# Moving the zeroing of the stacked Q/K buffers into its own schedule step

A Trainium2 kernel in raw Bass, reviewed for correctness before it was run.

## The reference

~~~python
import numpy as np
import jax
import jax.numpy as jnp
def _softmax(x, axis=-1):
    return jax.nn.softmax(x, axis=axis)
def _gelu(x):
    return jax.nn.gelu(x, approximate=True)
def _silu(x):
    return jax.nn.silu(x)
def _sigmoid(x):
    return jax.nn.sigmoid(x)
def _layernorm(x, axis=-1, eps=1e-05):
    m = jnp.mean(x, axis=axis, keepdims=True)
    v = jnp.var(x, axis=axis, keepdims=True)
    return (x - m) / jnp.sqrt(v + eps)
def _scatter_add(tgt, idx, src, axis=0):
    return tgt.at[idx].add(src)
def _segment_sum(src, seg, n):
    return jax.ops.segment_sum(src, seg, n)
kernel_name = 'mk_seq_preln_d2_jaxref_r8_98706d'
def setup_inputs(seed: int=0):
    np.random.seed(seed)
    _w = jnp.asarray
    def _L0_attn_setup():
        import jax, jax.numpy as jnp
        import numpy as np
        EMBED_DIM = 128
        NUM_HEADS = 16
        EFF_HEADS = NUM_HEADS // 2
        HEAD_DIM = EMBED_DIM // NUM_HEADS
        LAMBDA_INIT = 0.8
        B, N = (2, 256)
        key = jax.random.key(seed)
        ks = jax.random.split(key, 14)
        s = 0.02
        return {'x': jax.random.normal(ks[0], (B, N, EMBED_DIM), dtype=jnp.float32), 'Wq': jax.random.normal(ks[1], (EMBED_DIM, EMBED_DIM), dtype=jnp.float32) * s, 'bq': jnp.zeros((EMBED_DIM,), dtype=jnp.float32), 'Wk': jax.random.normal(ks[2], (EMBED_DIM, EMBED_DIM), dtype=jnp.float32) * s, 'bk': jnp.zeros((EMBED_DIM,), dtype=jnp.float32), 'Wv': jax.random.normal(ks[3], (EMBED_DIM, EMBED_DIM), dtype=jnp.float32) * s, 'bv': jnp.zeros((EMBED_DIM,), dtype=jnp.float32), 'Wp': jax.random.normal(ks[4], (EMBED_DIM, EMBED_DIM), dtype=jnp.float32) * s, 'bp': jnp.zeros((EMBED_DIM,), dtype=jnp.float32), 'lambda_q1': jax.random.normal(ks[5], (EFF_HEADS, 1, HEAD_DIM), dtype=jnp.float32) * s, 'lambda_k1': jax.random.normal(ks[6], (EFF_HEADS, 1, HEAD_DIM), dtype=jnp.float32) * s, 'lambda_q2': jax.random.normal(ks[7], (EFF_HEADS, 1, HEAD_DIM), dtype=jnp.float32) * s, 'lambda_k2': jax.random.normal(ks[8], (EFF_HEADS, 1, HEAD_DIM), dtype=jnp.float32) * s}
    _L0_attn_in = _L0_attn_setup()
    def _L0_ffn_setup():
        import jax, jax.numpy as jnp
        import numpy as np
        import math
        DMODEL = 128
        DFF = 512
        NUM_EXPERTS = 8
        TOPK = 2
        CAP_FACTOR = 1.25
        EPS = 1.1920929e-07
        def _trunc_normal(key, shape, fan_in, scale=1.0):
            std = scale * (1.0 / fan_in) ** 0.5
            return jax.random.truncated_normal(key, -2.0, 2.0, shape, jnp.float32) * std
        key = jax.random.key(seed)
        ks = jax.random.split(key, 5)
        return {'x': jax.random.normal(ks[0], (2, 256, DMODEL), jnp.float32), 'router_weight': _trunc_normal(ks[1], (NUM_EXPERTS, DMODEL), DMODEL), 'ff_pre_act_weight': _trunc_normal(ks[2], (NUM_EXPERTS, DFF, DMODEL), DMODEL), 'gate_weight': _trunc_normal(ks[3], (NUM_EXPERTS, DFF, DMODEL), DMODEL), 'ff_post_act_weight': _trunc_normal(ks[4], (NUM_EXPERTS, DMODEL, DFF), DFF)}
    _L0_ffn_in = _L0_ffn_setup()
    def _L1_attn_setup():
        import jax, jax.numpy as jnp
        import numpy as np
        D_MODEL = 128
        NUM_HEADS = 16
        D_HEAD = 64
        N_CTX = 256
        BATCH = 4
        NEG_INF = -10000000000.0
        key = jax.random.key(seed)
        k1, k2, k3, k4, k5 = jax.random.split(key, 5)
        s = 1.0 / np.sqrt(D_MODEL).astype(np.float32)
        x = jax.random.normal(k1, (BATCH, N_CTX, D_MODEL), dtype=jnp.float32)
        W_K = jax.random.normal(k2, (NUM_HEADS, D_HEAD, D_MODEL), dtype=jnp.float32) * s
        W_Q = jax.random.normal(k3, (NUM_HEADS, D_HEAD, D_MODEL), dtype=jnp.float32) * s
        W_V = jax.random.normal(k4, (NUM_HEADS, D_HEAD, D_MODEL), dtype=jnp.float32) * s
        W_O = jax.random.normal(k5, (D_MODEL, NUM_HEADS * D_HEAD), dtype=jnp.float32) * s
        return {'x': x, 'W_K': W_K, 'W_Q': W_Q, 'W_V': W_V, 'W_O': W_O}
    _L1_attn_in = _L1_attn_setup()
    def _L1_ffn_setup():
        import jax, jax.numpy as jnp
        import numpy as np
        K = 4
        ROUTED_SCALING = 1.0
        NORM_TOPK = True
        def _gate(hidden_states, router_w, router_bias):
            logits = jnp.einsum('bsh,he->bse', hidden_states, router_w).astype(jnp.float32)
            scores = jax.nn.softmax(logits, axis=-1)
            corrected = scores + router_bias
            _, top_k_indices = jax.lax.top_k(corrected, K)
            top_k_weights = jnp.take_along_axis(scores, top_k_indices, axis=-1)
            if NORM_TOPK:
                top_k_weights = top_k_weights / (top_k_weights.sum(-1, keepdims=True) + 1e-20)
            top_k_weights = top_k_weights * ROUTED_SCALING
            return (top_k_weights.astype(hidden_states.dtype), top_k_indices)
        key = jax.random.key(seed)
        ks = jax.random.split(key, 9)
        B, S, H, E, I, IS = (2, 128, 128, 8, 64, 256)
        sc = 0.02
        return {'hidden_states': jax.random.normal(ks[0], (B, S, H), jnp.float32), 'router_w': jax.random.normal(ks[1], (H, E), jnp.float32) * sc, 'router_bias': jnp.zeros((), jnp.float32), 'gate_w': jax.random.normal(ks[2], (E, H, I), jnp.float32) * sc, 'up_w': jax.random.normal(ks[3], (E, H, I), jnp.float32) * sc, 'down_w': jax.random.normal(ks[4], (E, I, H), jnp.float32) * sc, 's_gate_w': jax.random.normal(ks[5], (H, IS), jnp.float32) * sc, 's_up_w': jax.random.normal(ks[6], (H, IS), jnp.float32) * sc, 's_down_w': jax.random.normal(ks[7], (IS, H), jnp.float32) * sc}
    _L1_ffn_in = _L1_ffn_setup()
    _d = {'L0_attn_x': _L0_attn_in['x'], 'L0_attn_Wq': _L0_attn_in['Wq'], 'L0_attn_bq': _L0_attn_in['bq'], 'L0_attn_Wk': _L0_attn_in['Wk'], 'L0_attn_bk': _L0_attn_in['bk'], 'L0_attn_Wv': _L0_attn_in['Wv'], 'L0_attn_bv': _L0_attn_in['bv'], 'L0_attn_Wp': _L0_attn_in['Wp'], 'L0_attn_bp': _L0_attn_in['bp'], 'L0_attn_lambda_q1': _L0_attn_in['lambda_q1'], 'L0_attn_lambda_k1': _L0_attn_in['lambda_k1'], 'L0_attn_lambda_q2': _L0_attn_in['lambda_q2'], 'L0_attn_lambda_k2': _L0_attn_in['lambda_k2'], 'L0_ffn_router_weight': _L0_ffn_in['router_weight'], 'L0_ffn_ff_pre_act_weight': _L0_ffn_in['ff_pre_act_weight'], 'L0_ffn_gate_weight': _L0_ffn_in['gate_weight'], 'L0_ffn_ff_post_act_weight': _L0_ffn_in['ff_post_act_weight'], 'L1_attn_W_K': _L1_attn_in['W_K'], 'L1_attn_W_Q': _L1_attn_in['W_Q'], 'L1_attn_W_V': _L1_attn_in['W_V'], 'L1_attn_W_O': _L1_attn_in['W_O'], 'L1_ffn_router_w': _L1_ffn_in['router_w'], 'L1_ffn_router_bias': _L1_ffn_in['router_bias'], 'L1_ffn_gate_w': _L1_ffn_in['gate_w'], 'L1_ffn_up_w': _L1_ffn_in['up_w'], 'L1_ffn_down_w': _L1_ffn_in['down_w'], 'L1_ffn_s_gate_w': _L1_ffn_in['s_gate_w'], 'L1_ffn_s_up_w': _L1_ffn_in['s_up_w'], 'L1_ffn_s_down_w': _L1_ffn_in['s_down_w']}
    _x0 = _d['L0_attn_x']
    _d['L0_attn_x'] = jax.random.normal(jax.random.fold_in(jax.random.key(seed), 1), (8, 512, 128), dtype=_x0.dtype)
    del _x0
    return _d
def reference(L0_attn_x, L0_attn_Wq, L0_attn_bq, L0_attn_Wk, L0_attn_bk, L0_attn_Wv, L0_attn_bv, L0_attn_Wp, L0_attn_bp, L0_attn_lambda_q1, L0_attn_lambda_k1, L0_attn_lambda_q2, L0_attn_lambda_k2, L0_ffn_router_weight, L0_ffn_ff_pre_act_weight, L0_ffn_gate_weight, L0_ffn_ff_post_act_weight, L1_attn_W_K, L1_attn_W_Q, L1_attn_W_V, L1_attn_W_O, L1_ffn_router_w, L1_ffn_router_bias, L1_ffn_gate_w, L1_ffn_up_w, L1_ffn_down_w, L1_ffn_s_gate_w, L1_ffn_s_up_w, L1_ffn_s_down_w):
    def _L0_attn_ref(x, Wq, bq, Wk, bk, Wv, bv, Wp, bp, lambda_q1, lambda_k1, lambda_q2, lambda_k2):
        import jax, jax.numpy as jnp
        import numpy as np
        EMBED_DIM = 128
        NUM_HEADS = 16
        EFF_HEADS = NUM_HEADS // 2
        HEAD_DIM = EMBED_DIM // NUM_HEADS
        LAMBDA_INIT = 0.8
        B, N = (2, 256)
        Bb, Nn, C = x.shape
        H, H2, hd = (NUM_HEADS, EFF_HEADS, HEAD_DIM)
        scale = hd ** (-0.5)
        q = (x @ Wq.T + bq).reshape(Bb, Nn, H, hd).transpose(0, 2, 1, 3)
        k = (x @ Wk.T + bk).reshape(Bb, Nn, H, hd).transpose(0, 2, 1, 3)
        v = (x @ Wv.T + bv).reshape(Bb, Nn, H, hd).transpose(0, 2, 1, 3)
        q1, q2 = (q[:, :H2], q[:, H2:])
        k1, k2 = (k[:, :H2], k[:, H2:])
        v1, v2 = (v[:, :H2], v[:, H2:])
        l1 = jnp.exp(jnp.minimum((lambda_q1 * lambda_k1).sum((-1, -2)), 5.0))
        l2 = jnp.exp(jnp.minimum((lambda_q2 * lambda_k2).sum((-1, -2)), 5.0))
        lv = (l1 - l2 + LAMBDA_INIT).mean()
        a1 = jax.nn.softmax(jnp.einsum('bhnd,bhmd->bhnm', q1, k1) * scale, axis=-1)
        x1 = jnp.einsum('bhnm,bhmd->bhnd', a1, v1).transpose(0, 2, 1, 3).reshape(Bb, Nn, C // 2)
        a2 = jax.nn.softmax(jnp.einsum('bhnd,bhmd->bhnm', q2, k2) * scale, axis=-1)
        x2 = jnp.einsum('bhnm,bhmd->bhnd', a2, v2).transpose(0, 2, 1, 3).reshape(Bb, Nn, C // 2)
        out = jnp.concatenate([x1 - lv * x2, x2], axis=-1) @ Wp.T + bp
        return out
    def _L0_ffn_ref(x, router_weight, ff_pre_act_weight, gate_weight, ff_post_act_weight):
        import jax, jax.numpy as jnp
        import numpy as np
        import math
        DMODEL = 128
        DFF = 512
        NUM_EXPERTS = 8
        TOPK = 2
        CAP_FACTOR = 1.25
        EPS = 1.1920929e-07
        def _trunc_normal(key, shape, fan_in, scale=1.0):
            std = scale * (1.0 / fan_in) ** 0.5
            return jax.random.truncated_normal(key, -2.0, 2.0, shape, jnp.float32) * std
        orig_shape = x.shape
        h = x.reshape(-1, DMODEL)
        T = h.shape[0]
        logits = jnp.einsum('th,eh->te', h, router_weight)
        probs = jax.nn.softmax(logits.astype(jnp.float32), axis=-1)
        topk_probs, selected = jax.lax.top_k(probs, TOPK)
        topk_probs = topk_probs / jnp.maximum(topk_probs.sum(-1, keepdims=True), EPS)
        flat_tokens = jnp.repeat(jnp.arange(T), TOPK)
        flat_experts = selected.reshape(-1)
        flat_weights = topk_probs.reshape(-1)
        A = T * TOPK
        capacity = max(1, math.ceil(CAP_FACTOR * A / NUM_EXPERTS))
        weight_order = jnp.argsort(-flat_weights, stable=True)
        grouped_order = jnp.argsort(flat_experts[weight_order], stable=True)
        sort_order = weight_order[grouped_order]
        se = flat_experts[sort_order]
        st = flat_tokens[sort_order]
        sw = flat_weights[sort_order]
        counts = jnp.bincount(se, length=NUM_EXPERTS)
        offsets = jnp.cumsum(counts) - counts
        slot = jnp.arange(A) - offsets[se]
        keep = slot < capacity
        sw = jnp.where(keep, sw, 0.0)
        token_wsum = jnp.zeros(T, jnp.float32).at[st].add(sw)
        kept_w = sw / jnp.maximum(token_wsum[st], EPS)
        FC = NUM_EXPERTS * capacity
        dispatch = jnp.where(keep, se * capacity + slot, FC)
        expert_inputs = jnp.zeros((FC + 1, DMODEL), x.dtype).at[dispatch].set(h[st])
        expert_inputs = expert_inputs[:FC].reshape(NUM_EXPERTS, capacity, DMODEL)
        pre = jnp.einsum('ech,edh->ecd', expert_inputs, ff_pre_act_weight)
        gate = jnp.einsum('ech,edh->ecd', expert_inputs, gate_weight)
        expert_out = jnp.einsum('ecd,ehd->ech', pre * jax.nn.silu(gate), ff_post_act_weight)
        eo_flat = jnp.concatenate([expert_out.reshape(FC, DMODEL), jnp.zeros((1, DMODEL), x.dtype)], axis=0)
        updates = eo_flat[dispatch] * kept_w.astype(x.dtype)[:, None]
        out = jnp.zeros((T, DMODEL), x.dtype).at[st].add(updates)
        return out.reshape(orig_shape)
    def _L1_attn_ref(x, W_K, W_Q, W_V, W_O):
        import jax, jax.numpy as jnp
        import numpy as np
        D_MODEL = 128
        NUM_HEADS = 16
        D_HEAD = 64
        N_CTX = 256
        BATCH = 4
        NEG_INF = -10000000000.0
        b, q_len, d_model = x.shape
        d_head = W_K.shape[1]
        K = jnp.einsum('bpd,ihd->biph', x, W_K)
        Q = jnp.einsum('bpd,ihd->biph', x, W_Q)
        V = jnp.einsum('bpd,ihd->biph', x, W_V)
        scores = jnp.einsum('biph,biqh->biqp', K, Q)
        mask = jnp.tril(jnp.ones((q_len, q_len), dtype=bool))
        scores = jnp.where(mask[None, None, :, :], scores, NEG_INF)
        attn = jax.nn.softmax(scores / np.sqrt(d_head).astype(np.float32), axis=-1)
        z = jnp.einsum('biph,biqp->biqh', V, attn)
        z_flat = jnp.transpose(z, (0, 2, 1, 3)).reshape(b, q_len, -1)
        out = jnp.einsum('bqf,df->bqd', z_flat, W_O)
        return out
    def _L1_ffn_ref(hidden_states, router_w, router_bias, gate_w, up_w, down_w, s_gate_w, s_up_w, s_down_w):
        import jax, jax.numpy as jnp
        import numpy as np
        K = 4
        ROUTED_SCALING = 1.0
        NORM_TOPK = True
        def _gate(hidden_states, router_w, router_bias):
            logits = jnp.einsum('bsh,he->bse', hidden_states, router_w).astype(jnp.float32)
            scores = jax.nn.softmax(logits, axis=-1)
            corrected = scores + router_bias
            _, top_k_indices = jax.lax.top_k(corrected, K)
            top_k_weights = jnp.take_along_axis(scores, top_k_indices, axis=-1)
            if NORM_TOPK:
                top_k_weights = top_k_weights / (top_k_weights.sum(-1, keepdims=True) + 1e-20)
            top_k_weights = top_k_weights * ROUTED_SCALING
            return (top_k_weights.astype(hidden_states.dtype), top_k_indices)
        B, S, H = hidden_states.shape
        tk_w, tk_i = _gate(hidden_states, router_w, router_bias)
        hf = hidden_states.reshape(-1, H)
        tk_w = tk_w.reshape(-1, K)
        tk_i = tk_i.reshape(-1, K)
        gate_all = jnp.einsum('nh,ehi->nei', hf, gate_w)
        up_all = jnp.einsum('nh,ehi->nei', hf, up_w)
        act = jax.nn.silu(gate_all) * up_all
        down_all = jnp.einsum('nei,eih->neh', act, down_w)
        sel = jnp.take_along_axis(down_all, tk_i[:, :, None], axis=1)
        routed = (sel * tk_w[:, :, None]).sum(axis=1).reshape(B, S, H)
        g = jnp.einsum('bsh,hm->bsm', hidden_states, s_gate_w)
        u = jnp.einsum('bsh,hm->bsm', hidden_states, s_up_w)
        shared = jnp.einsum('bsm,mh->bsh', jax.nn.silu(g) * u, s_down_w)
        return routed + shared
    x = L0_attn_x
    x = x + _L0_attn_ref(_layernorm(x, axis=-1), L0_attn_Wq, L0_attn_bq, L0_attn_Wk, L0_attn_bk, L0_attn_Wv, L0_attn_bv, L0_attn_Wp, L0_attn_bp, L0_attn_lambda_q1, L0_attn_lambda_k1, L0_attn_lambda_q2, L0_attn_lambda_k2)
    x = x + _L0_ffn_ref(_layernorm(x, axis=-1), L0_ffn_router_weight, L0_ffn_ff_pre_act_weight, L0_ffn_gate_weight, L0_ffn_ff_post_act_weight)
    x = x + _L1_attn_ref(_layernorm(x, axis=-1), L1_attn_W_K, L1_attn_W_Q, L1_attn_W_V, L1_attn_W_O)
    x = x + _L1_ffn_ref(_layernorm(x, axis=-1), L1_ffn_router_w, L1_ffn_router_bias, L1_ffn_gate_w, L1_ffn_up_w, L1_ffn_down_w, L1_ffn_s_gate_w, L1_ffn_s_up_w, L1_ffn_s_down_w)
    return x
_drawn_inputs = setup_inputs
def setup_inputs(seed=0):
    import zlib
    import numpy as np
    out = dict(_drawn_inputs(seed))
    spreads = {'L0_attn_bq': (0.0, 0.8),
     'L0_attn_bk': (0.0, 2.0),
     'L0_attn_bv': (0.0, 0.1),
     'L0_attn_bp': (0.0, 0.1)}
    factors = {'L0_attn_Wq': 8.0,
     'L0_attn_Wk': 8.0,
     'L0_attn_Wv': 4.94,
     'L0_attn_lambda_q1': 64.0,
     'L0_attn_lambda_k1': 37.723,
     'L0_attn_lambda_q2': 27.385,
     'L0_attn_lambda_k2': 29.596,
     'L1_ffn_router_w': 8.0,
     'L1_ffn_gate_w': 8.0,
     'L1_ffn_up_w': 8.0,
     'L1_ffn_down_w': 8.0,
     'L1_ffn_s_gate_w': 8.0,
     'L1_ffn_s_up_w': 8.0,
     'L1_ffn_s_down_w': 8.0}
    for name, (base, spread) in spreads.items():
        noise = np.random.default_rng([zlib.crc32(name.encode()), seed]).standard_normal(out[name].shape)
        drawn = base * np.exp(spread * noise) if base else spread * noise
        out[name] = jnp.asarray(drawn.astype(out[name].dtype))
    for name, factor in factors.items():
        out[name] = (out[name] * factor).astype(out[name].dtype)
    return out
~~~

## The kernel before

This version deadlocked:

~~~text
DeadlockException: Deadlock detected!
simulate(): machine quiescent with 17 timeline(s) still parked — deadlock:
  core 0 I-10154: parked on SemWait { wait: SyncWait { sync_type: semaphore, id: 107, ant_name: Some("consts"), wait_mode: sem_ge_imm, wait_value: Some(13), wait_reg: None }, receive_overhead_ns: 4 }
  core 0 I-14069: parked on SemWait { wait: SyncWait { sync_type: semaphore, id: 120, ant_name: Some("scores"), wait_mode: sem_ge_imm, wait_value: Some(1), wait_reg: None }, receive_overhead_ns: 7 }
  core 0 I-14071: parked on DeviceAcquire { device: Engine { engine: DVE, component: WAIT_STAGE }, role: OTHER, parts: DeviceParts { mask: 65535, mode: 0 } }
  core 0 I-14073: parked on DeviceAcquire { device: Engine { engine: DVE, component: WAIT_STAGE }, role: OTHER, parts: DeviceParts { mask: 65535, mode: 0 } }
  core 0 I-14075: parked on DeviceAcquire { device: Engine { engine: DVE, component: WAIT_STAGE }, role: OTHER, parts: DeviceParts { mask: 65535, mode: 0 } }
  core 0 I-14077: parked on DeviceAcquire { device: Engine { engine: DVE, component: WAIT_STAGE }, role: OTHER, parts: DeviceParts { mask: 65535, mode: 0 } }
  core 0 I-14079: parked on DeviceAcquire { device: Engine { engine: DVE, component: WAIT_STAGE }, role: OTHER, parts: DeviceParts { mask: 65535, mode: 0 } }
  core 0 I-14081: parked on DeviceAcquire { device: Engine { engine: DVE, component: WAIT_STAGE }, role: OTHER, parts: DeviceParts { mask: 65535, mode: 0 } }
[cut]
~~~

Parts that the change does not touch are left out, as marked.

~~~python
from collections import Counter
import numpy as np
import concourse.bass as bass
from concourse import mybir
from concourse.alu_op_type import AluOpType as ALU
F32 = mybir.dt.float32
F32R = mybir.dt.float32r
BF16 = mybir.dt.bfloat16
I32 = mybir.dt.int32
U32 = mybir.dt.uint32
ACT = mybir.ActivationFunctionType
AX = mybir.AxisListType
NB = 8
NT = 32
E = 8
CAP = 1280
LIST = (3584, 512)
CH = (256, 128)
NCH = (35, 15)
ROWS = (NCH[0] * CH[0], NCH[1] * CH[1])
PASSES = [(h, n) for h in range(2) for n in range(NCH[h])]
NP_ = len(PASSES)
EPS = 1.1920929e-07
LN_EPS = 1e-5
NEG = -1e10
NG = 4 * NB
AR1_AT = 16512
NPT = 8
NWS = 4
NGR = 4
NP = 8
UNITS = [(b, r, qb) for b in range(NB) for r in range(8) for qb in (3, 0, 2, 1)]
NU = len(UNITS)
QK_SCALE = 8 ** -0.5
JS = (0, 2, 1, 3)
BITS = list(range(28, -1, -2))
# ... lines 37 to 44 left out
class Signal:
    def __init__(self, nc, name, marks, step=1):
        self.sem = nc.alloc_semaphore(name)
# ... lines 48 to 58 left out
class Chain:
    def __init__(self, nc, name):
        self.sem = nc.alloc_semaphore(name)
# ... lines 62 to 67 left out
class Load:
    def __init__(self, nc, name):
        self.sem = nc.alloc_semaphore(name)
# ... lines 71 to 76 left out
def schedule():
# ... lines 78 to 80 left out
    def prep(b):
        add("ln", "p", b)
        yield
        add("apply", "p", b)
        yield
        add("turn", b)
        yield
        add("q", b)
# ... lines 89 to 91 left out
        add("v", b)
        add("q_stack", b)
        yield
        add("k_stack", b)
        yield
    def quarter(Gr, kb):
# ... lines 98 to 101 left out
        add("at", b)
        yield
        add("op", b)
        yield
    def route(b):
        add("ln", "r", b)
        yield
        add("apply", "r", b)
        yield
        add("rturn", b)
        yield
        add("logits", "r", b)
        yield
        add("likely", "r", b)
        add("top", "r", b)
        yield
        add("chosen", "r", b)
        add("ahead", b)
        yield
        yield
        add("place", b)
        yield
        add("rows_at", b)
        yield
        for t in range(4):
            add("scatter", b, t)
            yield
    def table(h):
        add("table", h)
        yield
    def lead():
        for p in range(2):
            add("weights", p)
            add("rows", p)
            yield
    for x in prep(0):
        pass
    add("lam")
    add("consts")
    add("late")
    for kb in range(4):
        for unit in quarter(0, kb):
            add(*unit)
    add("parts", 0)
    add("shift", 0)
    add("land", 0)
    for kb in range(2):
        for unit in quarter(1, kb):
            add(*unit)
    PREP_AT = (9, 11, 12, 13, 14, 1, 2)
    work, proj, rout = iter(()), iter(()), []
    ready = False
    def route_step():
        while rout:
            if next(rout[0], 0) != 0:
                return
            rout.pop(0)
    for Gr in range(NG):
        b, g = Gr // 4, Gr % 4
        for kb in range(4):
            if Gr == 0 and kb == 0:
                work = prep(1)
            if 4 * g + kb == PREP_AT[0] and b + 2 < NB:
                work = prep(b + 2)
            before = (Gr, kb - 1) if kb else (Gr - 1, 3)
            four = quarter(Gr + 2, kb) if Gr + 2 < NG else []
            if Gr == 0 and kb < 2:
                four = quarter(1, kb + 2) + four
            for n, j in enumerate(JS):
                if n == 3:
                    if Gr < 2 or 4 * g + kb in PREP_AT:
                        next(work, None)
                    if before[0] >= 0:
                        for i in JS:
                            add("pv", *before, i)
# ... lines 177 to 196 left out
            if Gr == 0 and kb == 2:
                add("parts", 1)
                add("shift", 1)
                add("land", 1)
# ... lines 201 to 208 left out
            if kb == 3 and Gr + 2 < NG:
                add("parts", Gr + 2)
                ready = True
        if g == 1:
# ... lines 213 to 262 left out
    def prep1(b):
        add("ln", "c", b)
        yield
        add("apply", "c", b)
        yield
        add("turn1", b)
        yield
    def begin():
        yield from returned(0)
        yield from prep1(0)
        for a in range(2):
            add("heads", 0, 0, a)
            yield
    def chained(*parts):
        for p in parts:
            yield from p
    side = chained(last_batch(), route(NB - 1), table(1), qk_weights(), capacity())
# ... lines 280 to 319 left out
    def after_round(k, b):
        if k == 2 and b + 1 < NB:
            add("ln", "c", b + 1)
        if k == 3 and b + 1 < NB:
            add("apply", "c", b + 1)
        if b > 0:
            if k == 5:
                add("ln", "d", b - 1)
            elif k == 6:
                add("apply", "d", b - 1)
            elif k == 11:
                add("likely", "d", b - 1)
# ... lines 332 to 337 left out
    def last_route():
        add("op1", NB - 1)
        yield
        add("ln", "d", NB - 1)
        yield
        add("apply", "d", NB - 1)
        yield
        add("rturn1", NB - 1)
# ... lines 346 to 413 left out
def program(nc, T, out):
# ... lines 415 to 419 left out
    PE, DVE, ACTE, POOL, SP = (Engine(e) for e in (nc.tensor, nc.vector, nc.scalar, nc.gpsimd, nc.sync))
    V, S, G, M, Q = nc.vector, nc.scalar, nc.gpsimd, nc.tensor, nc.sync
    def sb(name, shape, dt=F32):
        return nc.alloc_sbuf_tensor(name, shape, dt)
    def dram(name, shape, dt=F32):
        return nc.dram_tensor(name, shape, dt, kind="Internal").ap()
# ... lines 426 to 429 left out
    x = sb("x", [128, NT, 128])
    identf = sb("identf", [128, 128])
    onesf = sb("onesf", [128, 128])
    ustrict = sb("ustrict", [128, 128])
# ... lines 434 to 437 left out
    bvp = sb("bvp", [128, 2, 128])
    lam = sb("lam", [8, 4, 8])
    lamw = sb("lamw", [8, 32])
    nlv = sb("nlv", [128, 1])
# ... lines 442 to 447 left out
    bank = [nc.alloc_psum_tensor(f"bank{i}", [128, 512], F32) for i in range(4)]
    pS = [nc.alloc_psum_tensor(f"pS{i}", [128, 1024], F32) for i in range(2)]
# ... lines 450 to 471 left out
    xsT = sb("xsT", [128, 512])
    zrow = sb("zrow", [128, 512])
    wv1, wo1 = sb("wv1", [128, 1024]), sb("wo1", [128, 8, 128])
    gw1, uw1, dw1 = sb("gw1", [128, 768]), sb("uw1", [128, 768]), sb("dw1", [128, 6, 128])
# ... lines 476 to 481 left out
    qst = [ab[:, i, 0] for i in range(2)]
    kst = [ab[:, i, 1] for i in range(2)]
    def zero_rows(i, a):
        return ar1r[64 * a + 32:64 * a + 64, 8192 * i:8192 * i + 8192].bitcast(F32)
    vst = [ar2[:, 2048 * i:2048 * i + 2048].rearrange("p (k h c) -> p k h c", k=4, h=16) for i in range(2)]
# ... lines 487 to 537 left out
    BY_ACT = ("turn", "shift", "at", "rturn", "place", "turn1", "rturn1")
    BY_DVE = ("q", "k", "v", "lam", "fin", "op", "logits", "table", "hit", "more", "tied", "heads", "op1", "down")
# ... lines 540 to 554 left out
    def misc_free(*use):
# ... lines 556 to 558 left out
        return (s_mact if was in s_mact.value else s_mdve).at(*was)
    s_id = Signal(nc, "consts", [(n,) for n in ("zero_id", "ones", "half", "identf", "v0z", "v0",
                                                "v1z", "v1", "mask0", "mask", "ustrict", "warm", "zrow")])
    s_seg = Signal(nc, "segments", [("seg",)])
    s_zd = Signal(nc, "zero_rows_by_dve", [(0,), (1,)])
    s_zp = Signal(nc, "zero_rows_by_pool", [(0,), (1,)])
    s_var = Signal(nc, "variance", of("ln"))
    s_rstd = Signal(nc, "rstd", of("ln"))
    s_norm = Signal(nc, "normed", of("apply"))
    s_xb = Signal(nc, "x_plus_bias", of("turn"))
    s_hi = Signal(nc, "qk_high", of("q", "k"))
    s_k0 = Signal(nc, "k_first", [(0,)])
# ... lines 571 to 574 left out
    s_mx = Signal(nc, "maxima", of("scores"))
    s_mp = Signal(nc, "max_parts", of("parts"))
    s_st = Signal(nc, "scores_turned", of("exp"))
    s_ex = Signal(nc, "exps", of("exp"))
# ... lines 579 to 625 left out
    a_w0, a_rt, a_cst, a_w1, a_wqk, a_zr = (Load(nc, f"a_{n}") for n in ("w0", "rt", "cst", "w1", "wqk", "zr"))
    a_ones, a_zq = Load(nc, "a_ones"), Load(nc, "a_zq")
    a_dq, a_dk, a_dm, a_qs, a_ks, a_ms, a_eo = (
        [Load(nc, f"a_{n}{i}") for i in range(2)] for n in ("dq", "dk", "dm", "qs", "ks", "ms", "eo"))
# ... lines 630 to 653 left out
    def sync_program():
        def load(sem, dst, src):
            Q.dma_start(dst, src).then_inc(*sem.inc())
        def begin():
            load(a_x[0], x[:, 0:4, :], xin[:, 0:4, :])
            for dst, src in ((w0, "W0"), (bqk, "bqk"), (bvp, "bvp"), (lam, "lam")):
                load(a_w0, whole(dst), T[src])
            for i in range(2):
# ... lines 662 to 673 left out
        def qk_weights(a):
# ... lines 675 to 680 left out
            load(a_wqk, wqk[a], T["wqk1"][a])
        def q_rows(b):
            i = b % 2
            if b >= 2:
# ... lines 685 to 688 left out
            Q.dma_start(dq[i][:, 8:16, :], qkp[0][:, 1, :]).then_inc(*a_dq[i].inc())
        def k_rows(b):
            i = b % 2
            if b == 0:
# ... lines 693 to 706 left out
        def clear(b, half):
            SP.wait_ge(*s_id.at("zrow"))
            h, at = (1, 0) if b == NB - 1 else (0, 512 * b)
            rows = rows_in[h].rearrange("(e n) d -> e n d", e=E)[4 * half:4 * half + 4, at:at + 512, :]
            Q.dma_start(rows.rearrange("e (p r) d -> p e (r d)", p=128),
                        zrow[:, None, :].broadcast_to([128, 4, 512])).then_inc(*a_zero[b].inc())
        def outward(p):
            i, (h, n) = p % 2, PASSES[p]
# ... lines 715 to 723 left out
        begin()
        mine = {"late": late, "q": q_rows, "k": k_rows, "shift": shift, "clear": clear,
                "outward": outward, "wqk": qk_weights, "down": down}
        for kind, key in order:
            if kind in mine:
                mine[kind](*key)
        for b in range(NB):
            SP.wait_ge(*a_out[b].at(1))
    def tensor_program():
        def turned(srcs, use):
            PE.wait_ge(*misc_free(*use))
            PE.wait_ge(*s_id.at("identf"))
            for t, s in enumerate(srcs):
                ins = M.transpose(misc[:, 128 * t:128 * t + 128], s, identf[:, :])
            ins.then_inc(*s_full.inc(*use))
        def turn(b):
            PE.wait_ge(*s_norm.at("p", b))
            turned([xn[:, t, :] for t in range(4)], ("turn", b))
        def q_rows(b):
            PE.wait_ge(*s_mact.at("turn", b))
            PE.wait_ge(*a_w0.at(4))
            PE.wait_ge(*misc_free("q", b))
            M.matmul(misc[:, :], w0[:, 0, :], xnT[b % 2][:, :], start=True, stop=True).then_inc(*s_full.inc("q", b))
        def k_rows(b):
            if b == 0:
                M.matmul(bank[0][:, :], w0[:, 1, :], xnT[0][:, :], start=True, stop=True).then_inc(*s_k0.inc(0))
                return
            PE.wait_ge(*misc_free("k", b))
            M.matmul(misc[:, :], w0[:, 1, :], xnT[b % 2][:, :], start=True, stop=True).then_inc(*s_full.inc("k", b))
        def v_rows(b):
            i = b % 2
            PE.wait_ge(*misc_free("v", b))
# ... lines 756 to 758 left out
            ins.then_inc(*s_full.inc("v", b))
        def lam_():
            PE.wait_ge(*s_nlv.at("dve"))
            PE.wait_ge(*s_id.at("ones"))
            PE.wait_ge(*misc_free("lam"))
            M.matmul(misc[:, 0:1], onesf[0:8, :], lamw[:, 23:24], start=True, stop=True).then_inc(*s_full.inc("lam"))
        def scores(Gr, c):
            b, i, qb, a = Gr // 4, 2 * (Gr % 4) + c // 8, c % 8 // 2, c % 2
            n, rows = s_sc.no[Gr, c], slice(64 * a, 64 * a + 64)
            PE.wait_ge(*a_qs[b % 2].at(4 * (b // 2 + 1)))
            PE.wait_ge(*a_ks[b % 2].at(4 * (b // 2 + 1)))
            PE.wait_ge(*a_ones.at(4))
            if n >= 3:
                PE.wait_ge(*s_mx.at(*s_mx.marks[n - 3]))
            M.matmul(bS[n % 3], qst[b % 2][rows, i, 128 * qb:128 * qb + 128], kst[b % 2][rows, i, :], start=True,
                     stop=True).then_inc(*s_sc.inc(Gr, c))
        def shift(Gr):
            i = Gr % 2
            PE.wait_ge(*s_mp.at(Gr))
            PE.wait_ge(*misc_free("shift", Gr))
            PE.wait_ge(*s_id.at("identf"))
            for q in range(4):
                ins = M.transpose(misc[0:8, 128 * q:128 * q + 128], mp[i][:, q, :], identf[:, :])
            ins.then_inc(*s_full.inc("shift", Gr))
        def exp_(Gr, kb, j):
            b, i, a = Gr // 4, 2 * (Gr % 4) + j // 2, j % 2
            n, rows = s_st.no[Gr, kb, j], slice(64 * a, 64 * a + 64)
            PE.wait_ge(*a_ones.at(4))
            PE.wait_ge(*a_ms[Gr % 2].at(2 * (Gr // 2 + 1)))
            if n >= 3:
                PE.wait_ge(*s_ex.at(*s_ex.marks[n - 3]))
            if n == 0:
                PE.wait_ge(*s_kfree.at(0))
            M.matmul(bST[n % 3], kst[b % 2][rows, i, 128 * kb:128 * kb + 128], qst[b % 2][rows, i, :], start=True,
                     stop=True).then_inc(*s_st.inc(Gr, kb, j))
        def pv(Gr, kb, j):
# ... lines 795 to 830 left out
        def place(b):
# ... lines 832 to 834 left out
            PE.wait_ge(*s_sel.at("r", b))
            PE.wait_ge(*s_id.at("ustrict"))
            PE.wait_ge(*misc_free("place", b))
            M.matmul(misc[:, 0:32], ustrict[:, :], flat(rsel, b), start=True, stop=False)
# ... lines 839 to 845 left out
        def xturn(p):
# ... lines 847 to 852 left out
            for t in range(w // 128):
                ins = M.transpose(row_bank[:, 128 * t:128 * t + 128], xe[p % NWS][:, t, :], identf[:, :])
            ins.then_inc(*s_xet.inc(p))
        def hidden(p, f):
# ... lines 857 to 868 left out
        def outward(p):
            i, (h, n) = p % 2, PASSES[p]
            w = CH[h]
            W = wx[p % NWS][:, 2, :].rearrange("p (f d) -> p f d", f=4)
# ... lines 873 to 933 left out
        def turnp(u, a):
# ... lines 935 to 941 left out
            for t in range(qb + 1):
                at_ = 128 * (qb - t if a else t)
                ins = M.transpose(tbank[a][:, at_:at_ + 128], pr_[pi][:, 128 * t:128 * t + 128], identf[:, :])
            ins.then_inc(*s_t1.inc(u, a))
        def values(pair, kb):
# ... lines 947 to 992 left out
        def turn4(t):
# ... lines 994 to 1000 left out
            for c in range(4):
                ins = M.transpose(bank[2][:, 128 * c:128 * c + 128], aa[i][:, 128 * c:128 * c + 128], identf[:, :])
            ins.then_inc(*s_t4.inc(t))
            PE.wait_ge(*misc_free("turn4", t))
            for c in range(2):
                ins = M.transpose(misc[:, 128 * c:128 * c + 128], aa[i][:, 512 + 128 * c:640 + 128 * c], identf[:, :])
            ins.then_inc(*s_full.inc("turn4", t))
        def down(t):
# ... lines 1009 to 1014 left out
            ins.then_inc(*s_full.inc("down", t))
        mine = {"turn": turn, "q": q_rows, "k": k_rows, "v": v_rows, "lam": lam_, "scores": scores, "shift": shift,
                "exp": exp_, "pv": pv, "fin": fin, "at": at, "op": op, "rturn": rturn, "logits": logits,
                "place": place, "table": table, "xturn": xturn, "hidden": hidden, "outward": outward,
# ... lines 1019 to 1021 left out
        for kind, key in order:
            if kind in mine:
                mine[kind](*key)
    def scalar_program():
        def turn(b):
            ACTE.wait_ge(*s_full.at("turn", b))
            if b >= 2:
                ACTE.wait_ge(*s_full.at("v", b - 2))
            S.copy(xnT[b % 2][:, :], misc[:, :]).then_inc(*s_mact.inc("turn", b))
        def q_rows(b):
            ACTE.wait_ge(*s_full.at("q", b))
            if b:
                ACTE.wait_ge(*a_dq[(b - 1) % 2].at(2 * ((b - 1) // 2 + 1)))
            S.activation(qkp[0][:, 0, :].bitcast(F32R), misc[:, :], ACT.Identity,
                         bias=bqk[:, 0:1]).then_inc(*s_hi.inc("q", b))
        def k_rows(b):
            if b == 0:
                ACTE.wait_ge(*s_k0.at(0))
# ... lines 1040 to 1049 left out
            S.activation(qkp[1][:, 0, :].bitcast(F32R), misc[:, :], ACT.Identity,
                         bias=bqk[:, 1:2]).then_inc(*s_hi.inc("k", b))
        def lam_():
            ACTE.wait_ge(*c_dve_lam)
            S.activation(lamw[:, 20:22], lamw[:, 18:20], ACT.Exp).then_inc(*s_lam.inc("act"))
        def consts():
            ACTE.wait_ge(*s_id.at("zrow"))
            for h in range(2):
                S.dma_start(rows_out[h][ROWS[h]:ROWS[h] + 1, :], zrow[0:1, 0:128]).then_inc(*a_zr.inc())
        def shift(Gr):
            i = Gr % 2
# ... lines 1061 to 1159 left out
        def turn4(t):
# ... lines 1161 to 1167 left out
            S.copy(aaT[i][:, 4:6, :],
                   misc[:, 0:256].rearrange("p (c n) -> p c n", c=2)).then_inc(*s_mact.inc("turn4", t))
        mine = {"turn": turn, "q": q_rows, "k": k_rows, "lam": lam_, "consts": consts, "shift": shift,
                "exp": exp_, "take": take, "at": at, "rturn": rturn, "logits": logits, "place": place,
                "xturn": xturn, "hidden": hidden, "turn1": turn1, "v1": v1_, "warm": warm_,
                "exp1": exp1, "turnp": turnp, "values": values, "rturn1": rturn1, "gate": gate,
                "gate2": gate2, "turn4": turn4}
        for kind, key in order:
            if kind in mine:
                mine[kind](*key)
    c_dve_lam = (nc.alloc_semaphore("lam_min"), 1)
    LN_SET = {"p": 0, "c": 0, "r": 1, "d": 1}
    def vector_program():
        def after():
            DVE.wait_ge(*c_dve.last())
        def ln(stage, b):
            stt, mv = ln_sets[LN_SET[stage]][0:2]
            if stage == "p":
# ... lines 1186 to 1194 left out
        APPLIED = {("p", b): ("turn", b) for b in range(NB)} | {("c", b): ("turn1", b) for b in range(NB)}
        xn_users = [APPLIED[k] for k in of("apply") if k in APPLIED]
        def apply(stage, b):
            mv, rstd = ln_sets[LN_SET[stage]][1], ln_sets[LN_SET[stage]][3]
            DVE.wait_ge(*s_rstd.at(stage, b))
# ... lines 1200 to 1218 left out
        def low_part(what, b, src):
            n = "qk".index(what)
            DVE.wait_ge(*s_hi.at(what, b))
            ins = V.scalar_tensor_tensor(qkp[n][:, 1, :].bitcast(F32R), src[:, :], bqk[:, n:n + 1], qkp[n][:, 0, :],
                                         ALU.add, ALU.subtract)
            ins.then_inc(*(s_kfree.inc(0) if (what, b) == ("k", 0) else s_mdve.inc(what, b)))
        def q_rows(b):
            low_part("q", b, misc)
        def k_rows(b):
            low_part("k", b, misc if b else bank[0])
        def v_rows(b):
            i = b % 2
            DVE.wait_ge(*s_full.at("v", b))
            DVE.wait_ge(*s_id.at(f"v{i}"))
            if b >= 2:
                DVE.wait_ge(*pv_done(b - 2))
            V.tensor_tensor(vst[i][:, :, :, 0:8], misc[:, :].rearrange("p (t h d) -> p t h d", t=4, h=16),
                            bvp[:, 0, :].rearrange("p (h d) -> p h d", d=8)[:, None, :, :]
                            .broadcast_to([128, 4, 16, 8]), ALU.add).then_inc(*s_mdve.inc("v", b))
        def lam_():
            DVE.wait_ge(*a_w0.at(4))
            V.tensor_tensor(lamw[:, 0:16].rearrange("p (a d) -> p a d", a=2), lam[:, 0:4:2, :], lam[:, 1:4:2, :],
                            ALU.mult).then_inc(*c_dve.inc())
            after()
            V.tensor_reduce(lamw[:, 16:18], lamw[:, 0:16].rearrange("p (a d) -> p a d", a=2), AX.X,
                            ALU.add).then_inc(*c_dve.inc())
            after()
            V.tensor_scalar(lamw[:, 18:20], lamw[:, 16:18], 5.0, None, ALU.min).then_inc(*c_dve_lam)
            DVE.wait_ge(*s_lam.at("act"))
            V.tensor_tensor(lamw[:, 22:23], lamw[:, 20:21], lamw[:, 21:22], ALU.subtract).then_inc(*c_dve.inc())
            after()
            V.tensor_scalar(lamw[:, 23:24], lamw[:, 22:23], 0.8, -1.0 / 8, ALU.add,
                            ALU.mult).then_inc(*s_nlv.inc("dve"))
            DVE.wait_ge(*s_full.at("lam"))
            V.tensor_copy(nlv[:, :], misc[:, 0:1]).then_inc(*s_mdve.inc("lam"))
        def consts():
            for i in range(2):
                V.memset(zero_rows(i, 0), 0.0).then_inc(*s_zd.inc(i))
            V.memset(segm[:, :], 1.0).then_inc(*c_dve.inc())
            after()
            V.memset(segm[:, 0:256:NT], 0.0)
            V.memset(rsum[:, 0, :], 0.0)
            V.memset(rsum[:, 29, :], 0.0).then_inc(*s_seg.inc("seg"))
        def scores(Gr, c):
            n = s_sc.no[Gr, c]
            col = 4 * (2 * (c // 8) + c % 2) + c % 8 // 2
            DVE.wait_ge(*s_sc.at(Gr, c))
            if Gr >= 2:
                DVE.wait_ge(*s_mp.at(Gr - 2))
            V.tensor_reduce(mx[Gr % 2][:, col:col + 1], bS[n % 3], AX.X, ALU.max,
                            negate=True).then_inc(*s_mx.inc(Gr, c))
        def fin(Gr):
            b, g = Gr // 4, Gr % 4
            mvw = misc[:, :].rearrange("p (t j c) -> p t j c", t=4, j=4)
            DVE.wait_ge(*s_full.at("fin", Gr))
            V.reciprocal(rden[:, :, :], mvw[:, :, :, 8]).then_inc(*c_dve.inc())
            after()
            if b >= 2:
                DVE.wait_ge(*s_full.at("at", b - 2))
            V.tensor_tensor(att[b % 2][:, :, 32 * g:32 * g + 32].rearrange("p t (j d) -> p t j d", j=4),
                            mvw[:, :, :, 0:8], rden[:, :, :, None].broadcast_to([128, 4, 4, 8]),
                            ALU.mult).then_inc(*s_mdve.inc("fin", Gr))
        def diff(b):
            i = b % 2
            DVE.wait_ge(*s_mdve.at("fin", 4 * b + 3))
            DVE.wait_ge(*s_mdve.at("lam"))
            V.scalar_tensor_tensor(att[i][:, :, 0:64], att[i][:, :, 64:128], nlv[:, 0:1], att[i][:, :, 0:64],
                                   ALU.mult, ALU.add).then_inc(*s_diff.inc(b))
        def op(b):
            DVE.wait_ge(*s_full.at("op", b))
            DVE.wait_ge(*s_xb.at(b))
            V.tensor_tensor(x[:, B4(b), :], misc[:, :].rearrange("p (t d) -> p t d", t=4), x[:, B4(b), :],
                            ALU.add).then_inc(*s_mdve.inc("op", b))
# ... lines 1292 to 1325 left out
        def place(b):
            B = B4(b)
# ... lines 1328 to 1518 left out
        def soft(u):
            w = 128 * (UNITS[u][2] + 1)
            DVE.wait_ge(*s_id.at("mask"))
            for a in range(2):
                c, pi = 2 * (u % 4) + a, (2 * u + a) % NP
# ... lines 1524 to 1534 left out
            if a == 0:
                return
            qb, i, w = UNITS[u][2], (u // 4) % 2, 128 * (UNITS[u][2] + 1)
            DVE.wait_ge(*s_t1.at(u, 1))
            V.tensor_copy(pT4[i][:, 3 - qb:4, w:w + 128],
                          tbank[1][:, 0:w].rearrange("p (t n) -> p t n", n=128)).then_inc(*s_td.inc(u, 1))
        def op1(b):
            xt = x[:, B4(b), :]
            DVE.wait_ge(*s_full.at("op1", b))
            V.tensor_tensor(xt, misc[:, :].rearrange("p (t d) -> p t d", t=4), xt,
                            ALU.add).then_inc(*s_mdve.inc("op1", b))
        def weigh1(b):
            B = B4(b)
            DVE.wait_ge(*s_sel.at("d", b))
            V.tensor_tensor(rq[:, B, :], rp[:, B, :], rsel[:, B, :], ALU.mult).then_inc(*c_dve.inc())
            after()
            V.tensor_reduce(r32[0][:, B], rq[:, B, :], AX.X, ALU.add).then_inc(*c_dve.inc())
            after()
            V.tensor_scalar(r32[1][:, B], r32[0][:, B], 1e-20, None, ALU.add).then_inc(*c_dve.inc())
            after()
            V.reciprocal(r32[2][:, B], r32[1][:, B]).then_inc(*c_dve.inc())
            after()
            V.tensor_tensor(rw[:, B, :], rq[:, B, :], over(r32[2], b), ALU.mult).then_inc(*s_w1.inc(b))
        def gate2(t):
            i = t % 2
            DVE.wait_ge(*s_gs.at(t))
            if t >= 2:
                DVE.wait_ge(*s_full.at("turn4", t - 2))
            V.tensor_tensor(aa[i][:, 0:512], pS[i][:, 512:1024], sr[i][:, 0:512], ALU.mult).then_inc(*s_gm.inc(t))
            DVE.wait_ge(*s_gs2.at(t))
            V.tensor_tensor(aa[i][:, 512:768], bank[i][:, 256:512], sr[i][:, 512:768],
                            ALU.mult).then_inc(*s_gm2.inc(t))
        def down(t):
            DVE.wait_ge(*s_full.at("down", t))
            V.tensor_tensor(x[:, t, :], misc[:, 256:384], x[:, t, :], ALU.add).then_inc(*s_mdve.inc("down", t))
        mine = {"ln": ln, "apply": apply, "q": q_rows, "k": k_rows, "v": v_rows, "lam": lam_, "consts": consts,
                "scores": scores, "fin": fin, "diff": diff, "op": op, "logits": logits, "likely": likely,
                "bias": bias, "top": top, "chosen": chosen, "place": place, "rows_at": rows_at, "table": table,
                "hidden": hidden, "outward": outward, "weigh": weigh, "try": try_, "hit": hit_, "over": over_,
                "more": more, "tied": tied, "keep": keep, "back": back, "share": share, "combine": combine,
                "v1": v1_, "heads": heads, "soft": soft, "norm": norm, "turnp": turnp, "op1": op1,
                "weigh1": weigh1, "gate2": gate2, "down": down}
        for kind, key in order:
            if kind in mine:
                mine[kind](*key)
    def pool_program():
        def after():
            POOL.wait_ge(*c_pool.last())
        def begin():
            G.memset(identf[:, :], 0.0).then_inc(*s_id.inc("zero_id"))
            G.memset(onesf[:, :], 1.0).then_inc(*s_id.inc("ones"))
            G.memset(mhalf[:, :], -0.5).then_inc(*s_id.inc("half"))
            POOL.wait_ge(*s_id.at("zero_id"))
            G.affine_select(out=identf[:, :], in_=identf[:, :], compare_op=ALU.not_equal, fill=1.0, base=0,
                            pattern=[[-1, 128]], channel_multiplier=1).then_inc(*s_id.inc("identf"))
        def ones_of_v():
            for i in range(2):
                G.memset(ar2[:, 2048 * i:2048 * i + 2048], 0.0).then_inc(*s_id.inc(f"v{i}z"))
                POOL.wait_ge(*s_id.at(f"v{i}z"))
                G.memset(vst[i][:, :, :, 8:9], 1.0).then_inc(*s_id.inc(f"v{i}"))
        def consts():
            for i in range(2):
                G.memset(zero_rows(i, 1), 0.0).then_inc(*s_zp.inc(i))
                POOL.wait_ge(*s_zd.at(i))
                POOL.wait_ge(*s_zp.at(i))
                for a in range(2):
                    G.dma_start(kst[i][64 * a + 32:64 * a + 34, :, :],
                                T["ones"].bitcast(F32R).rearrange("p (i n) -> p i n", i=8)).then_inc(*a_ones.inc())
            G.memset(maskf[:, :], 0.0).then_inc(*s_id.inc("mask0"))
            POOL.wait_ge(*s_id.at("mask0"))
            G.affine_select(out=maskf[:, 384:512], in_=maskf[:, 384:512], compare_op=ALU.is_ge, fill=NEG, base=0,
                            pattern=[[-1, 128]], channel_multiplier=1).then_inc(*s_id.inc("mask"))
            G.affine_select(out=ustrict[:, :], in_=onesf[:, :], compare_op=ALU.is_gt, fill=0.0, base=0,
                            pattern=[[1, 128]], channel_multiplier=-1).then_inc(*s_id.inc("ustrict"))
            G.memset(warm[:, :], 0.0).then_inc(*s_id.inc("warm"))
            G.memset(zrow[:, :], 0.0).then_inc(*s_id.inc("zrow"))
        def ln(stage, b):
            mv, ve, rstd = ln_sets[LN_SET[stage]][1:4]
            POOL.wait_ge(*s_var.at(stage, b))
            POOL.wait_ge(*s_id.at("half"))
            G.tensor_scalar(ve[:, :], mv[:, :, 1], LN_EPS, None, ALU.add).then_inc(*c_pool.inc())
            after()
            G.tensor_tensor(rstd[:, :], ve[:, :], mhalf[:, 0:4], ALU.pow).then_inc(*s_rstd.inc(stage, b))
            if (stage, b) == ("p", 0):
                ones_of_v()
        def turn(b):
            POOL.wait_ge(*s_norm.at("p", b))
            POOL.wait_ge(*a_w0.at(4))
            G.tensor_tensor(x[:, B4(b), :], x[:, B4(b), :], bvp[:, 1, :][:, None, :].broadcast_to([128, 4, 128]),
                            ALU.add).then_inc(*s_xb.inc(b))
        def q_stack(b):
            i = b % 2
            POOL.wait_ge(*a_dq[i].at(2 * (b // 2 + 1)))
            POOL.wait_ge(*a_zq.at(2))
            if b < 2:
                POOL.wait_ge(*s_zd.at(b))
                POOL.wait_ge(*s_zp.at(b))
            if b >= 2:
                POOL.wait_ge(*st_done(b - 2))
            heads = dq[i].bitcast(F32R).rearrange("(i a) c n -> a c i n", a=2)
            for a in range(2):
                for n in range(2):
                    at_, rows = 64 * a + 16 * n, 18 if n else 16
                    G.dma_start(qst[i][at_:at_ + rows, :, :], heads[a][0:rows]).then_inc(*a_qs[i].inc())
        def k_stack(b):
            i = b % 2
            POOL.wait_ge(*a_dk[i].at(3 * (b // 2 + 1)))
# ... lines 1642 to 1644 left out
            for a in range(2):
                for n in range(2):
                    at_ = 64 * a + 16 * n
                    G.dma_start(kst[i][at_:at_ + 16, :, :], heads[a][8 * n:8 * n + 16]).then_inc(*a_ks[i].inc())
        def parts(Gr):
            i = Gr % 2
            mv_ = mx[i][:, :].rearrange("p (j q) -> p q j", j=4)
# ... lines 1652 to 1667 left out
        def chosen(stage, b):
            B, K = B4(b), (2 if stage == "r" else 4)
# ... lines 1670 to 1737 left out
                POOL.wait_ge(*st_done(NB - 2))
            G.indirect_dma_start(
                wx_at[i], None, wx_rows,
                bass.IndirectOffsetOnAxis(ap=widx[h][:, n:n + 1], axis=0)).then_inc(*a_wx[i].inc())
        def fetch(b, t, n):
            h = int(b == NB - 1)
            if b:
                POOL.wait_ge(*s_comb.at(b - 1, t))
            else:
                POOL.wait_ge(*pv_done(NB - 1))
            POOL.wait_ge(*a_zr.at(2))
            POOL.wait_ge(*s_idx.at("idx"))
            if h:
                POOL.wait_ge(*a_eo[0].at((NP_ + 1) // 2))
                POOL.wait_ge(*a_eo[1].at(NP_ // 2))
            else:
                POOL.wait_ge(*a_eo[0].at((NCH[0] + 1) // 2))
                POOL.wait_ge(*a_eo[1].at(NCH[0] // 2))
            G.indirect_dma_start(
                gat[t][n], None, rows_out[h],
                bass.IndirectOffsetOnAxis(ap=idx[n][:, 4 * b + t:4 * b + t + 1],
                                          axis=0)).then_inc(*a_ga[t].inc())
        def norm(u):
            w, c = 128 * (UNITS[u][2] + 1), 2 * (u % 4)
            POOL.wait_ge(*s_r1.at(u))
            for a in range(2):
                p = pr_[(2 * u + a) % NP][:, 0:w]
                G.tensor_scalar(p, p, rd1[:, c + a:c + a + 1], 1.0, ALU.mult, ALU.mult).then_inc(*s_p1.inc(u, a))
        def gate2(t):
            POOL.wait_ge(*s_gm.at(t))
            POOL.wait_ge(*s_w1.at(t // 4))
            av = aa[t % 2][:, 0:512].rearrange("p (e n) -> p e n", e=E)
            G.tensor_tensor(av, av, rw[:, t, :][:, :, None].broadcast_to([128, E, 64]),
                            ALU.mult).then_inc(*s_aw.inc(t))
        begin()
        mine = {"ln": ln, "turn": turn, "consts": consts, "q_stack": q_stack, "k_stack": k_stack, "parts": parts,
                "land": land, "chosen": chosen, "ahead": ahead,
                "place": place, "rows_at": rows_at, "scatter": scatter, "rows": rows, "weights": weights,
                "fetch": fetch, "norm": norm, "gate2": gate2}
        for kind, key in order:
            if kind in mine:
                mine[kind](*key)
    sync_program()
    tensor_program()
    scalar_program()
    vector_program()
    pool_program()
def layout(inputs):
    f = {k: np.asarray(v) for k, v in inputs.items()}
    c = np.ascontiguousarray
    r = {}
    r["x"] = c(f["L0_attn_x"].reshape(4096, 128))
    r["W0"] = c(np.stack([f["L0_attn_W" + n].T for n in "qkvp"], axis=1))
    r["bqk"] = c(np.stack([f["L0_attn_bq"], f["L0_attn_bk"]], axis=1))
    r["bvp"] = c(np.broadcast_to(np.stack([f["L0_attn_bv"], f["L0_attn_bp"]])[None], (128, 2, 128)))
    r["lam"] = c(np.stack([f["L0_attn_lambda_" + n][:, 0, :] for n in ("q1", "k1", "q2", "k2")], axis=1))
    r["rt0"] = c(f["L0_ffn_router_weight"].T)
    r["wx"] = c(np.stack([f["L0_ffn_ff_pre_act_weight"].transpose(0, 2, 1), f["L0_ffn_gate_weight"].transpose(0, 2, 1),
                          f["L0_ffn_ff_post_act_weight"].reshape(8, 128, 4, 128).transpose(0, 3, 2, 1)
                          .reshape(8, 128, 512)], axis=2))
    r["wqk1"] = c(np.concatenate([f["L1_attn_W_" + n].reshape(1024, 128).T.reshape(128, 2, 512).transpose(1, 0, 2)
                                  for n in "QK"]))
    r["wv1"] = c(f["L1_attn_W_V"].reshape(1024, 128).T)
    r["wo1"] = c(f["L1_attn_W_O"].T.reshape(8, 128, 128).transpose(1, 0, 2))
    for n, m in (("gw1", "gate_w"), ("uw1", "up_w")):
        r[n] = c(np.concatenate([f["L1_ffn_" + m].transpose(1, 0, 2).reshape(128, 512), f["L1_ffn_s_" + m]], axis=1))
    r["dw1"] = c(np.concatenate([f["L1_ffn_down_w"].reshape(512, 128), f["L1_ffn_s_down_w"]])
                 .reshape(6, 128, 128).transpose(1, 0, 2))
    r["ones"] = np.ones((2, 4096), np.float32)
    r["zeros"] = np.zeros((16, 1024), np.float32)
    r["rt1"] = c(f["L1_ffn_router_w"])
# ... lines 1809 to 1812 left out
    r["cst"] = c(np.concatenate(
        [row(np.arange(35)), 128 * row(np.arange(70)) + p, p, row(np.tile([0] + [1] * 7, 4))]
# ... lines 1815 to 1817 left out
def kernel(**inputs):
# ... lines 1819 to 1822 left out
    T = {n: nc.dram_tensor("in_" + n, a.shape, mybir.dt.from_np(a.dtype), kind="ExternalInput").ap()
         for n, a in arrays.items()}
    out = nc.dram_tensor("out", (4096, 128), F32, kind="ExternalOutput").ap()
# ... lines 1826 to 1829 left out
~~~

## The change

The layer-0 attention stacks high and low parts of Q and K in two alternating SBUF buffers; the unused contraction rows must be zero and two K rows must be one. This work leaves `consts` and becomes a schedule unit `zero`, one per buffer. Buffer 0 is prepared before `prep(0)`, whose `q_stack` needs it, and buffer 1 after `consts`, before `prep(1)` starts. DVE clears rows 32–63, Pool clears rows 96–127, and Pool then loads the ones rows by DMA.

~~~diff
--- before.py
+++ after.py
@@ -133,12 +133,14 @@
         for p in range(2):
             add("weights", p)
             add("rows", p)
             yield
+    add("zero", 0)
     for x in prep(0):
         pass
     add("lam")
     add("consts")
+    add("zero", 1)
     add("late")
     for kb in range(4):
         for unit in quarter(0, kb):
             add(*unit)
@@ -1250,11 +1252,11 @@
             V.tensor_scalar(lamw[:, 23:24], lamw[:, 22:23], 0.8, -1.0 / 8, ALU.add,
                             ALU.mult).then_inc(*s_nlv.inc("dve"))
             DVE.wait_ge(*s_full.at("lam"))
             V.tensor_copy(nlv[:, :], misc[:, 0:1]).then_inc(*s_mdve.inc("lam"))
+        def zero(i):
+            V.memset(zero_rows(i, 0), 0.0).then_inc(*s_zd.inc(i))
         def consts():
-            for i in range(2):
-                V.memset(zero_rows(i, 0), 0.0).then_inc(*s_zd.inc(i))
             V.memset(segm[:, :], 1.0).then_inc(*c_dve.inc())
             after()
             V.memset(segm[:, 0:256:NT], 0.0)
             V.memset(rsum[:, 0, :], 0.0)
@@ -1566,9 +1568,9 @@
                             ALU.mult).then_inc(*s_gm2.inc(t))
         def down(t):
             DVE.wait_ge(*s_full.at("down", t))
             V.tensor_tensor(x[:, t, :], misc[:, 256:384], x[:, t, :], ALU.add).then_inc(*s_mdve.inc("down", t))
-        mine = {"ln": ln, "apply": apply, "q": q_rows, "k": k_rows, "v": v_rows, "lam": lam_, "consts": consts,
+        mine = {"ln": ln, "apply": apply, "q": q_rows, "k": k_rows, "v": v_rows, "lam": lam_, "zero": zero, "consts": consts,
                 "scores": scores, "fin": fin, "diff": diff, "op": op, "logits": logits, "likely": likely,
                 "bias": bias, "top": top, "chosen": chosen, "place": place, "rows_at": rows_at, "table": table,
                 "hidden": hidden, "outward": outward, "weigh": weigh, "try": try_, "hit": hit_, "over": over_,
                 "more": more, "tied": tied, "keep": keep, "back": back, "share": share, "combine": combine,
@@ -1591,16 +1593,17 @@
             for i in range(2):
                 G.memset(ar2[:, 2048 * i:2048 * i + 2048], 0.0).then_inc(*s_id.inc(f"v{i}z"))
                 POOL.wait_ge(*s_id.at(f"v{i}z"))
                 G.memset(vst[i][:, :, :, 8:9], 1.0).then_inc(*s_id.inc(f"v{i}"))
+        def zero(i):
+            POOL.wait_ge(*s_id.at("zrow" if i else "identf"))
+            G.memset(zero_rows(i, 1), 0.0).then_inc(*s_zp.inc(i))
+            POOL.wait_ge(*s_zd.at(i))
+            POOL.wait_ge(*s_zp.at(i))
+            for a in range(2):
+                G.dma_start(kst[i][64 * a + 32:64 * a + 34, :, :],
+                            T["ones"].bitcast(F32R).rearrange("p (i n) -> p i n", i=8)).then_inc(*a_ones.inc())
         def consts():
-            for i in range(2):
-                G.memset(zero_rows(i, 1), 0.0).then_inc(*s_zp.inc(i))
-                POOL.wait_ge(*s_zd.at(i))
-                POOL.wait_ge(*s_zp.at(i))
-                for a in range(2):
-                    G.dma_start(kst[i][64 * a + 32:64 * a + 34, :, :],
-                                T["ones"].bitcast(F32R).rearrange("p (i n) -> p i n", i=8)).then_inc(*a_ones.inc())
             G.memset(maskf[:, :], 0.0).then_inc(*s_id.inc("mask0"))
             POOL.wait_ge(*s_id.at("mask0"))
             G.affine_select(out=maskf[:, 384:512], in_=maskf[:, 384:512], compare_op=ALU.is_ge, fill=NEG, base=0,
                             pattern=[[-1, 128]], channel_multiplier=1).then_inc(*s_id.inc("mask"))
@@ -1769,9 +1772,9 @@
             av = aa[t % 2][:, 0:512].rearrange("p (e n) -> p e n", e=E)
             G.tensor_tensor(av, av, rw[:, t, :][:, :, None].broadcast_to([128, E, 64]),
                             ALU.mult).then_inc(*s_aw.inc(t))
         begin()
-        mine = {"ln": ln, "turn": turn, "consts": consts, "q_stack": q_stack, "k_stack": k_stack, "parts": parts,
+        mine = {"ln": ln, "turn": turn, "zero": zero, "consts": consts, "q_stack": q_stack, "k_stack": k_stack, "parts": parts,
                 "land": land, "chosen": chosen, "ahead": ahead,
                 "place": place, "rows_at": rows_at, "scatter": scatter, "rows": rows, "weights": weights,
                 "fetch": fetch, "norm": norm, "gate2": gate2}
         for kind, key in order:
~~~

## The check

The check is the build for the chip, then a run in the instruction-level simulator with its race detector on. The run must end, and the outputs must be finite and agree with the reference within bounds. The ways it can end:

A. it passes
B. a data race: two accesses to the same memory (SBUF, PSUM or DRAM) that nothing orders, a PSUM bank conflict among them
C. a semaphore race: a wait that different increments can meet, or an increment or clear that is not ordered with a wait and can change what the wait sees
D. deadlock or hang: instructions wait on each other for ever, whether the build finds the cycle, the simulator stops, or the run times out
E. NaN or inf turns up in an output or on the way
F. wrong values: finite, but they differ from the reference by more than the check allows
G. a read of memory that was never written or still holds another tile's data, or an access out of bounds
H. the build refuses the kernel: no space, an operand or instruction that the hardware rules do not allow, or a check of the builder such as low-precision accumulation
I. the chip stops the program with an error

## The review, before the run

**The old deadlock.** Pool's `q_stack(0)` runs inside `prep(0)` and waits `s_zp.at(0)`. Its only increment stood later in Pool's own stream, in `consts`. That also explains the ACT wait on `consts` >= 13 (`zrow`) and DVE parked on the first `scores`. Now `add("zero", 0)` precedes `prep(0)`, so `s_zp` reaches 1 before `q_stack(0)`.

**Cycles in the new order.**
- DVE `zero(0)` is DVE's first instruction and has no wait. Pool `zero(0)` waits `identf`, which `begin()` increments fourth on `s_id`, then `s_zd` >= 1 and `s_zp` >= 1. All three are reachable.
- Pool `zero(1)` waits `zrow` (13), the last increment of Pool's preceding `consts`, then `s_zd` >= 2. DVE gives that after `lam` and `consts`. DVE's `lam` needs ACT's exponentials and PE's `lam` matmul, and both come before anything that needs `zero(1)`. The old run shows DVE finishing `lam` and `consts`, since it parked on `scores`.
- PE's first `scores` waits `a_ones.at(4)`, so it needs both `zero` units. Both precede `quarter(0, kb)` in the order.
- `prep(1)` is first stepped at `Gr == 0`, after `zero(1)`, so `q_stack(1)` finds `s_zd` and `s_zp` at 2.

**Counts.**
- `s_zd` and `s_zp` have marks 0 and 1, each incremented once, in order.
- `s_id` still runs `zero_id` … `identf`, `v0z` … `v1` (in `ln("p", 0)`), then `mask0` … `zrow`. `zero` adds waits on it and no increments.
- `a_ones` gets 2 DMAs for each buffer, 4 in all. The visible waits use the full total, so no partial count can satisfy one.

**Buffer contents.** For each half `a`, `zero_rows` covers rows 64a+32 to 64a+63 over 8192 columns, which is both Q and K of buffer i.
- K rows 0–31 come from `k_stack` (16+16), rows 32–33 from the ones DMA, and 34–63 stay zero.
- Q rows 0–15 and 16–33 come from `q_stack` (16+18), and 34–63 stay zero.
- Nothing in the 64-row contraction is left unwritten.

**Ordering of writes and reads.**
- The ones DMA overwrites rows both engines cleared. Pool waits `s_zd` and `s_zp` before issuing it.
- `q_stack` rewrites rows 32–33 and waits on the same two signals for b < 2. `k_stack` stops at row 31 of each half, so it does not meet the zeroed rows.
- PE is ordered after both memsets through Pool's waits and then `a_ones` and `a_qs`.
- The two memsets cover disjoint partitions, 32–63 and 96–127. Start partitions and shapes are those the previous build accepted.
- The extra Pool waits on `identf` and `zrow` only wait for the preceding Pool work; they cannot block.

**Other uses of the arena.** Moving buffer 0's clear to the front could collide with an earlier tenant of `ar1r`. The visible initial loads go to `x`, `w0`, `bqk`, `bvp` and `lam`, which are not there. Buffer 1 is cleared before anything visible uses it. The end of the second buffer is column 16384, which is the width of `ar1r`.

**Dispatch.** `zero` is added to the DVE and Pool tables and is absent from the visible SP, ACT and PE entries, so only the two intended engines run it. `consts` loses exactly the moved lines. The DVE `segm`/`rsum` chain and the Pool mask chain are otherwise unchanged.

**Numerics.** No arithmetic changes. Zeros and ones are exact in float32r.

**Least trust.** The previous run stopped at the first score, so it says nothing about everything after that point: `land`, the routing, the experts and layer 1. A fault there would appear only now. The elided lines of `k_stack`, `late` and `land` could also hold an ordering that the text does not show. No visible line supports a specific failure.

Chances: A 0.69, B 0.09, C 0.03, D 0.06, E 0.02, F 0.06, G 0.02, H 0.02, I 0.01.

Forecast: A

## The result

The version passed the check. It also gave the right result on a Trainium2 chip.

## Why

**The old cycle is gone.** Before the change, Pool's stream ran `q_stack(0)` inside `prep(0)` and came to `consts` only later. `q_stack(0)` waits `POOL.wait_ge(*s_zp.at(b))`. The only increment, `.then_inc(*s_zp.inc(i))`, stood in Pool's later `consts`, so Pool waited for itself.

The printed parked waits fit this: one on `consts` >= 13 (`zrow` is the thirteenth mark, incremented at the end of Pool's `consts`) and one on `scores` >= 1. No wait on `s_zp` is among the printed lines; the rest of the message is cut. Now `add("zero", 0)` stands before `prep(0)`, and the run ends.

**Both engines' halves had to move.** In Pool's stream, `zero(0)` now stands before `ln("p", 0)`. It waits `s_zd.at(0)`, which DVE's `zero(0)` supplies as its first instruction, with no wait. Had the DVE memset stayed in `consts`, DVE would first reach `apply("p", 0)`, which waits `s_rstd`. Pool's `ln` gives that only after `zero(0)`, so the two would have held each other. Not run.

**The wait differs per buffer.** `POOL.wait_ge(*s_id.at("zrow" if i else "identf"))` asks buffer 0 for mark 4, done in `begin()`, and buffer 1 for mark 13, done in the `consts` just before. With `zrow` for both, or with `zero(1)` placed ahead of `consts`, Pool would wait for its own later increment. Not run. The text does not show whether these two waits are needed; they follow the increments they name.

**The first score needs both buffers.** PE waits `a_ones.at(4)`, and each `zero` issues two ones DMAs. `zero(1)` precedes `quarter(0, kb)` in the order. On DVE it follows `lam` and `consts`, whose inputs do not depend on a score. Left behind the first quarter, `zero(1)` would have followed DVE's first `scores` in DVE's stream. DVE would have waited there for PE, and PE for `a_ones`. Not run.

**Overlapping writes stay ordered.** DVE clears partitions 32–63 and Pool 96–127. The ones DMAs write K rows 32–33 and 96–97, one pair in each engine's half. Hence both `s_zd.at(i)` and `s_zp.at(i)` come before the issue. Dropping either would leave one DMA unordered with the memset of its rows. Not run. `q_stack` writes Q rows 32–33 of each half over cleared bytes and waits on the same two signals for `b < 2`.

**No row of the contraction is left unwritten.** In each 64-row half, K gets rows 0–31 from `k_stack`, 32–33 from the ones and zeros to row 63. Q gets 0–33 from `q_stack` and zeros after. The zeroed 8192 columns equal two blocks of 8 × 512, Q and K, provided `ab` views the same arena; its definition is left out.

**Not settled.** The passing run covers everything after the first score, but `land`, `late`, most of layer 1 and parts of `k_stack` are left out. Their ordering is known only from the result.

## On a chip

A simulator pass, race detector included, is a result of the simulator's model. On the chip, the Trainium skill's "GPSIMD Engine Reference" says that consecutive Pool instructions do not order the Q7 cores against one another. The run on a Trainium2 chip gave the right result, which supports the kernel's waits without proving each one necessary.

## The review in hindsight

The forecast of a pass was right. The deciding step was finding the old cycle inside one stream: "Its only increment stood later in Pool's own stream, in `consts`". The review then matched the waits in the new unit with increments that can be reached, including "`zrow` (13), the last increment of Pool's preceding `consts`" and it counted the four DMAs behind PE's `a_ones.at(4)`.

It used the earlier message well: DVE parked on `scores` means that `lam` and `consts` had been passed on that engine, so `zero(1)` is reachable there.

It also assigned the parked `consts` >= 13 wait to ACT. The message does not name the engine, and SP's `clear` waits on the same mark, but the code bears the review out: DVE had passed `lam`, whose exponentials ACT supplies, and ACT's next unit is `consts`, which waits on `zrow`.

It was also sound to say that the earlier run gave no evidence beyond the first score and to lower its confidence for that.

## What to carry to other kernels

When initialisation moves earlier to break a deadlock, list for each engine's stream what stands before each wait and each increment. A wait whose only increment comes later in the same stream never ends. Move every engine's share of a handshake together, and recheck any wait on a counter whose marks come from a step that did not move. Before a DMA overwrites part of a cleared region, confirm that the engine that issues it first waits for every engine that clears bytes it touches.
